# A change to a kernel

A Trainium2 kernel in raw Bass. Each change is traced through the code before it is run; then its result is given, and at the end why.

## The inputs

From the reference program:

~~~python
kernel_name = 'mk_recurrent_d2_jaxref_r8_7e8f4d'
~~~

The reference program's inputs, by name, type and shape:

~~~text
L0_attn_hs: float32 [4, 1024, 128]
L0_attn_ln1_g: float32 [128]
L0_attn_ln1_b: float32 [128]
L0_attn_ln2_g: float32 [128]
L0_attn_ln2_b: float32 [128]
L0_attn_ca_sub_w: float32 [2, 384, 128]
L0_attn_ca_Wl_w: float32 [1, 2]
L0_attn_ca_W_w: float32 [384, 128]
L0_attn_ca_B_w: float32 [384, 128]
L0_attn_ca_sub_b: float32 [2, 384]
L0_attn_ca_Wl_b: float32 [1, 2]
L0_attn_ca_W_b: float32 [384]
L0_attn_ca_B_b: float32 [384]
L0_attn_cp_sub_w: float32 [2, 128, 128]
L0_attn_cp_Wl_w: float32 [1, 2]
L0_attn_cp_W_w: float32 [128, 128]
L0_attn_cp_B_w: float32 [128, 128]
L0_attn_cp_sub_b: float32 [2, 128]
L0_attn_cp_Wl_b: float32 [1, 2]
L0_attn_cp_W_b: float32 [128]
L0_attn_cp_B_b: float32 [128]
L0_attn_cf_sub_w: float32 [2, 512, 128]
L0_attn_cf_Wl_w: float32 [1, 2]
L0_attn_cf_W_w: float32 [512, 128]
L0_attn_cf_B_w: float32 [512, 128]
L0_attn_cf_sub_b: float32 [2, 512]
L0_attn_cf_Wl_b: float32 [1, 2]
L0_attn_cf_W_b: float32 [512]
L0_attn_cf_B_b: float32 [512]
L0_attn_cm_sub_w: float32 [2, 128, 512]
L0_attn_cm_Wl_w: float32 [1, 2]
L0_attn_cm_W_w: float32 [128, 512]
L0_attn_cm_B_w: float32 [128, 512]
L0_attn_cm_sub_b: float32 [2, 128]
L0_attn_cm_Wl_b: float32 [1, 2]
L0_attn_cm_W_b: float32 [128]
L0_attn_cm_B_b: float32 [128]
L0_ffn_cn_w1: float32 [128, 128]
L0_ffn_cn_b1: float32 [128]
L0_ffn_cn_w2: float32 [128, 64]
L0_ffn_cn_b2: float32 [64]
L0_ffn_cn_w3: float32 [64, 32]
L0_ffn_cn_b3: float32 [32]
L0_ffn_cn_w4: float32 [32, 1]
L0_ffn_cn_b4: float32 [1]
L0_ffn_gc_w1: float32 [128, 64]
L0_ffn_gc_b1: float32 [64]
L0_ffn_gc_w2: float32 [64, 32]
L0_ffn_gc_b2: float32 [32]
L0_ffn_gc_w3: float32 [32, 1]
L0_ffn_gc_b3: float32 [1]
L0_ffn_adaptive_range: float32 [1]
L1_attn_Wq: float32 [128, 128]
L1_attn_Wk: float32 [128, 128]
L1_attn_Wv: float32 [128, 128]
L1_attn_Wo: float32 [128, 128]
L1_ffn_w1s: float32 [128, 512]
L1_ffn_w2s: float32 [128, 512]
L1_ffn_w3s: float32 [512, 128]
L1_ffn_W1: float32 [8, 128, 512]
L1_ffn_W2: float32 [8, 128, 512]
L1_ffn_W3: float32 [8, 512, 128]
L1_ffn_Wg: float32 [128, 8]
~~~

## The kernel

This version passes the check below. Parts that the changes do not touch are left out, as marked.

~~~python
from contextlib import ExitStack
import concourse.bass as bass
from concourse import mybir
ALU = mybir.AluOpType
ACT = mybir.ActivationFunctionType
AX = mybir.AxisListType
F32 = mybir.dt.float32
BF16 = mybir.dt.bfloat16
P = 128
B, S, D = 4, 1024, 128
T = B * S
NT = T // P
TPB = S // P
CH = 512
NC = T // CH
H, HD = 16, 8
PAIRS = B * H // 2
INTER = 512
NI = INTER // P
NE = 8
# ... lines 21 to 32 left out
def after(engine, semaphore, count):
    if isinstance(count, int) and count <= 0:
        return
    engine.wait_ge(semaphore, count)
# ... lines 37 to 42 left out
def normalise(v, src, out, work, s, tiles, n):
    at = slice(tiles[0], tiles[-1] + 1)
    v.wait_ge(s.std, n + 1)
    v.reciprocal(work.rstd[:, at], work.std[:, at]).then_inc(s.rstd, 1)
    v.wait_ge(s.rstd, n + 1)
    for t in tiles:
        v.tensor_scalar(out[:, t, :], src[:, t, :], work.mv[:, t, 0:1], work.rstd[:, t:t + 1],
                        ALU.subtract, ALU.mult).then_inc(s.out, 1)
# ... lines 51 to 58 left out
def layer_norm_scalar(act, k, work, s, tiles):
    at = slice(tiles[0], tiles[-1] + 1)
    act.wait_ge(s.mv, tiles[-1] + 1)
    act.activation(work.std[:, at], work.mv[:, at, 1], ACT.Sqrt, bias=k.eps[:, 0:1]).then_inc(s.std, 1)
# ... lines 63 to 82 left out
def stage_weights(nc, sem, io, k):
    with ExitStack() as ctx:
        sb = lambda n, s, d=F32: ctx.enter_context(nc.sbuf_tensor(n, s, d))
        gs = {n: sb(f"gen_{n}", [P, GEN]) for n in ("s0", "s1", "W", "B")}
# ... lines 87 to 94 left out
        h = k.hs
        s0, s1 = layer_norm_names(sem, "n0"), layer_norm_names(sem, "n1")
        xn_turned, h_turned, xn_out, h_out = (sem(n) for n in ("xn_turned", "h_turned", "xn_out", "h_out"))
        lin = {n: {m: io[f"L0_attn_{n}_{m}"] for m in ("sub_w", "Wl_w", "W_w", "B_w", "sub_b", "Wl_b", "W_b", "B_b")}
# ... lines 99 to 101 left out
        for g in ("s0", "s1", "W", "B"):
            for n, at, cols in (("ca", W_CA, 3), ("cp", W_CP, 1), ("cf", W_CF, 4)):
                src = lin[n]["sub_w"][int(g[1])] if g[0] == "s" else lin[n][g + "_w"]
                loads.append((gs[g][:, at:at + cols * P].rearrange("p (c i) -> p c i", i=P),
                              src.rearrange("(c p) i -> p c i", p=P)))
            src = lin["cm"]["sub_w"][int(g[1])] if g[0] == "s" else lin["cm"][g + "_w"]
            loads.append((gs[g][:, W_CM:W_CM + INTER], src))
            for n, at, cols in (("ca", C_CA, 3), ("cp", C_CP, 1), ("cf", C_CF, 4), ("cm", C_CM, 1)):
                src = lin[n]["sub_b"][int(g[1])] if g[0] == "s" else lin[n][g + "_b"]
                loads.append((gs[g][:, at:at + cols], src.rearrange("(c p) -> p c", p=P)))
            for n, at, lo in (("ca", R_V, 256), ("cp", R_CP, 0), ("cm", R_CM, 0)):
                src = lin[n]["sub_b"][int(g[1])] if g[0] == "s" else lin[n][g + "_b"]
                loads.append((gs[g][:, at:at + P], src[lo:lo + P].partition_broadcast(P)))
# ... lines 115 to 117 left out
        for j, n in enumerate(("Wq", "Wk", "Wv", "Wo")):
            loads.append((l1w[:, j, :], io["L1_attn_" + n]))
        parts = [(W_CA, 384, 0), (W_CP, P, 2), (W_CF, 512, 4), (W_CM, 512, 6), (C_CA, 3, 8), (C_CP, 1, 10),
                 (C_CF, 4, 12), (C_CM, 1, 14), (R_V, P, 8), (R_CP, P, 10), (R_CM, P, 14)]
        xv = tokens(io["L0_attn_hs"])
        ln_cols = [(k.ln_cols[:, j:j + 1], io["L0_attn_" + n].rearrange("(p a) -> p a", a=1))
                   for j, n in enumerate(("ln1_g", "ln1_b", "ln2_g", "ln2_b"))]
        loads += ln_cols
        with nc.Block() as block:
# ... lines 127 to 133 left out
            def _(act):
                act.wait_ge(consts, 10)
                for w, s in ((w0, s0), (w1, s1)):
# ... lines 137 to 142 left out
                act.dma_start(k.xs_dram.rearrange("(i p) d -> p i d", p=P),
                              empty[:, :].unsqueeze(1).broadcast_to([P, BLOCKS, D])).then_inc(k.rows_cleared, 16)
                act.wait_ge(blended, 2 * len(parts))
                act.activation(gen[:, :], gen[:, :], ACT.Tanh).then_inc(squashed, 1)
# ... lines 147 to 150 left out
            def _(pool):
# ... lines 152 to 168 left out
                for lo, at, sign in ((64, 0, 1.0), (96, 32, -1.0), (0, 64, -1.0), (32, 96, 1.0)):
                    pool.wait_ge(consts, n)
                    t = k.perm[lo:lo + 32, at:at + 32]
# ... lines 172 to 183 left out
            def _(v):
                layer_norm_vector(v, k.x, k.xn, w0, s0, lambda n: v.wait_ge(k.x_loaded[n], 16))
                layer_norm_vector(v, k.xn, h, w1, s1, lambda n: v.wait_ge(s0.out, TPB * (n + 1)))
                v.wait_ge(loaded, 16 * len(loads))
                for c in range(NC):
                    v.wait_ge(h_turned, 4 * c + 4)
                    v.tensor_scalar(k.hT[:, c * CH:(c + 1) * CH], k.ps[:, 2 + c % 2, :], k.ln_cols[:, 0:1],
                                    k.ln_cols[:, 1:2], ALU.mult, ALU.add).then_inc(h_out, 1)
                for n, (at, cols, w) in enumerate(parts):
                    v.tensor_scalar(gen[:, at:at + cols], gs["s0"][:, at:at + cols], wl[:, w:w + 1], None,
                                    ALU.mult).then_inc(blended, 1)
                v.wait_ge(blended, len(parts))
                for n, (at, cols, w) in enumerate(parts):
                    v.scalar_tensor_tensor(out=gen[:, at:at + cols], in0=gs["s1"][:, at:at + cols],
                                           scalar=wl[:, w + 1:w + 2], in1=gen[:, at:at + cols],
                                           op0=ALU.mult, op1=ALU.add).then_inc(blended, 1)
                v.wait_ge(squashed, 1)
                v.tensor_tensor(gen[:, :], gen[:, :], gs["W"][:, :], ALU.mult).then_inc(scaled, 1)
                v.wait_ge(scaled, 1)
                v.tensor_tensor(gen[:, :], gen[:, :], gs["B"][:, :], ALU.add).then_inc(scaled, 1)
# ... lines 204 to 210 left out
            def _(pe):
                pe.wait_ge(consts, 10)
                turn_tensor(pe, k, k.xn, lambda t: pe.wait_ge(s0.out, t + 1), 0, xn_out, xn_turned)
                turn_tensor(pe, k, h, lambda t: pe.wait_ge(s1.out, t + 1), 2, h_out, h_turned)
# ... lines 215 to 229 left out
def stage_qkv(nc, sem, k):
    with ExitStack() as ctx:
        sb = lambda n, s, d=F32: ctx.enter_context(nc.sbuf_tensor(n, s, d))
# ... lines 233 to 241 left out
        with nc.Block() as block:
# ... lines 243 to 253 left out
            def parts(i, c):
                b, at = c // 2, (c % 2) * CH
                return [part[i][:, b % 2, j, at:at + CH] for j in range(3)]
# ... lines 257 to 294 left out
            def _(v):
                v.memset(k.v_rows[:, :, :, :, :, :], 1.0).then_inc(v_ones, 1)
                v.wait_ge(v_ones, 1)
                def v_rows(c):
                    v.wait_ge(v_proj, 4 * c + 4)
                    for t in range(4 * c, 4 * c + 4):
                        v.tensor_tensor(k.v_rows[:, t // TPB, :, t % TPB, :, 0:HD],
# ... lines 302 to 304 left out
                                        ALU.add).then_inc(v_out, 1)
# ... lines 306 to 326 left out
def stage_attention0(nc, sem, k):
    with ExitStack() as ctx:
        sb = lambda n, s, d=F32: ctx.enter_context(nc.sbuf_tensor(n, s, d))
# ... lines 330 to 361 left out
        with nc.Block() as block:
# ... lines 363 to 408 left out
            def _(pool):
# ... lines 410 to 414 left out
                def parts(r, j):
# ... lines 416 to 420 left out
                    pool.tensor_tensor(part[0], nmax[i][:, :, :], zero[:, :, :], ALU.add).then_inc(split, 1)
# ... lines 422 to 424 left out
                    pool.tensor_tensor(part[1], nrest[i][:, :, :], zero[:, :, :], ALU.add).then_inc(split, 1)
# ... lines 426 to 485 left out
            def _(act):
                def run(r, j):
                    p = r * 4 + j
                    for e in range(4 * GROUPS):
# ... lines 490 to 493 left out
                        act.activation(probs[:, e % 8, 0:n], k.ps[:, 4 + e % 3, 0:n], ACT.Exp,
                                       scale=float(HD) ** -0.5).then_inc(exped, 1)
# ... lines 496 to 562 left out
def stage_gate0(nc, sem, io, k):
    with ExitStack() as ctx:
        sb = lambda n, s, d=F32: ctx.enter_context(nc.sbuf_tensor(n, s, d))
# ... lines 566 to 574 left out
        th, move = sb("th", [P, 2, CH]), sb("move", [P, 2, CH])
# ... lines 576 to 580 left out
        name = lambda n: io["L0_ffn_" + n]
# ... lines 582 to 592 left out
        a1_out, a2_out, a3_out, th_out, twisted, moved, stepped, coupled = (
            sem(f"g_{n}") for n in ("a1", "a2", "a3", "th", "twisted", "moved", "stepped", "coupled"))
        QUADS = CYCLES * NC // 4
        chunk = lambda m: slice(m % NC * CH, (m % NC + 1) * CH)
        twist_bank = lambda m: 3 if m % 2 else 7
        with nc.Block() as block:
# ... lines 599 to 619 left out
            def _(pool):
                pool.memset(w3[:, :], 0.0).then_inc(zeroed, 1)
                pool.memset(w4w[:, :, :], 0.0).then_inc(zeroed, 1)
                for c in range(NC):
                    at = slice(4 * c, 4 * c + 4)
                    pool.tensor_tensor(k.hs[:, at, :], k.xn[:, at, :],
                                       k.bias_rows[:, P:2 * P].unsqueeze(1).broadcast_to([P, 4, D]), ALU.add)\
                        .then_inc(begun, 1)
                pool.wait_ge(begun, NC)
                for m in range(4 * QUADS):
                    pool.wait_ge(moved, m + 1)
                    pool.tensor_tensor(k.xnT[:, chunk(m)], k.xnT[:, chunk(m)], move[:, m % 2, :], ALU.add)\
                        .then_inc(stepped, 1)
                    if m % NC == NC - 1 and m > NC:
                        for b in range(m // NC * 2 - 2, m // NC * 2):
                            at = slice(b * S, (b + 1) * S)
                            pool.wait_ge(in_o[b], 32)
                            pool.tensor_tensor(even[:, at], even[:, at], odd[:, at], ALU.add).then_inc(joined, 1)
            @block.vector
            def _(v):
                v.tensor_reduce(mean[:, :], k.xnT[:, :].rearrange("p (b s) -> p b s", s=S), AX.X, ALU.add).then_inc(small, 1)
                v.wait_ge(small, 1)
                v.tensor_scalar(mean[:, :], mean[:, :], 1.0 / S, None, ALU.mult).then_inc(small, 1)
                v.wait_ge(loaded, 16 * (len(pre) + len(blocks)))
                v.wait_ge(zeroed, 2)
                v.tensor_scalar(u3w[:, :], k.ones_row[0:32, :], u3[:, 0:1], None, ALU.mult).then_inc(small, 1)
                v.tensor_scalar(half_b4[:, :], b4[:, :], 0.5, None, ALU.mult).then_inc(small, 1)
                for i in range(4):
                    rows = slice(32 * i, 32 * i + 32)
                    v.tensor_scalar(w4w[rows, i, :], k.ones_row[rows, :], w4[rows, 0:1], None, ALU.mult).then_inc(small, 1)
                v.tensor_scalar(c1[:, :], rng[:, :], 0.3, None, ALU.mult).then_inc(coef, 1)
                v.wait_ge(gl_act, 3)
                v.tensor_scalar(c0[:, :], gf[:, :], 1.4, 0.3 - 1.0, ALU.mult, ALU.add).then_inc(coef, 1)
                v.wait_ge(coef, 2)
                v.tensor_scalar(c0[:, :], c0[:, :], rng[:, 0:1], 0.1, ALU.mult, ALU.add).then_inc(coef, 1)
                v.wait_ge(coef, 3)
                v.wait_ge(in_sums, 32)
                v.tensor_tensor(sums[:, 0, :], sums[:, 0, :], sums[:, 1, :], ALU.add).then_inc(total, 1)
                v.wait_ge(total, 1)
                v.reciprocal(rsum[:, :], sums[:, 0, :]).then_inc(inverse, 1)
                for m in range(4 * QUADS):
                    b = m % NC // (NC // B)
                    v.wait_ge(th_out, m + 1)
                    v.tensor_scalar(th[:, m % 2, :], th[:, m % 2, :], c1[:, 0:1], c0[:, b:b + 1], ALU.mult, ALU.add)\
# ... lines 664 to 667 left out
                    v.tensor_tensor(move[:, m % 2, :], th[:, m % 2, :], k.ps[:, twist_bank(m), :], ALU.mult).then_inc(moved, 1)
                v.wait_ge(in_over, 64)
                for b in range(B):
                    at = slice(b * S, (b + 1) * S)
                    v.wait_ge(joined, b + 1)
                    v.tensor_tensor(even[:, at], even[:, at], over[:, at], ALU.mult).then_inc(normed, 1)
                v.wait_ge(normed, B)
            @block.scalar
            def _(act):
                act.wait_ge(small, 8)
                for src, dst, b, f, rows, n in ((2, g1, d1, ACT.Gelu, 64, 1), (3, g2, d2, ACT.Gelu, 32, 2),
                                                (4, gf, d3, ACT.Sigmoid, P, 3)):
# ... lines 680 to 687 left out
                for n in range(QUADS):
# ... lines 689 to 697 left out
                    for m in range(4 * n, 4 * n + 4):
                        act.wait_ge(mm4, m + 1)
                        after(act, moved, m - 1)
                        act.activation(th[:, m % 2, :], k.ps[:, 5 + m % 2, :], ACT.Tanh, bias=half_b4[:, 0:1], scale=0.5)\
                           .then_inc(th_out, 1)
            @block.tensor
            def _(pe):
# ... lines 705 to 721 left out
                for n in range(QUADS):
# ... lines 723 to 739 left out
                    for m in range(4 * n, 4 * n + 4):
                        pe.wait_ge(a3_out, n + 1)
                        after(pe, th_out, m - 1)
# ... lines 743 to 745 left out
def stage_mlp(nc, sem, k):
    with ExitStack() as ctx:
        sb = lambda n, s, d=F32: ctx.enter_context(nc.sbuf_tensor(n, s, d))
        sig, silu = sb("m_sig", [P, 2, CH]), sb("m_silu", [P, NC, CH])
        w, w3 = layer_norm_work(sb, "n2"), layer_norm_work(sb, "n3")
        s, s3 = layer_norm_names(sem, "n2"), layer_norm_names(sem, "n3")
        rows, hT = sb("h2_rows", [P, NT, D]), sb("h2T", [P, 2, CH])
        mid = sb("mid", [P, 2, NI, CH])
        gate_turned, sig_out, gated, proj, joined, turned, hT_out, up, act_out, down, summed, biased, weighed, added = (
            sem(f"m_{n}") for n in ("gate_turned", "sig", "gated", "proj", "joined", "turned", "hT", "up", "act", "down",
                                    "summed", "biased", "weighed", "added"))
# ... lines 757 to 759 left out
        as_rows = lambda ap: ap.rearrange("p (t d) -> p t d", d=D)
        GROUPS2 = [range(8 * g, 8 * g + 8) for g in range(4)]
        GROUPS3 = [range(0, NT - 8), range(NT - 8, NT)]
        with nc.Block() as block:
            @block.tensor
            def _(pe):
# ... lines 766 to 771 left out
                def raise_(c):
                    pe.wait_ge(hT_out, c + 1)
                    for i in range(NI):
                        n = NI * c + i
                        if n == 0:
                            pe.wait_ge(gated, NC)
                        after(pe, act_out, n - 3)
                        pe.matmul(k.ps[:, 2 + n % 4, :], k.wT[:, W_CF + i * P:W_CF + (i + 1) * P],
                                  hT[:, c % 2, :], start=True, stop=True).then_inc(up, 1)
                def lower(c):
                    pe.wait_ge(act_out, NI * c + NI)
                    after(pe, summed, c - 1)
                    if c == 0:
                        pe.wait_ge(joined, NC)
                    for t in range(4):
                        for i in range(NI):
                            mm = pe.matmul(k.ps[:, 6 + c % 2, t * P:(t + 1) * P], mid[:, c % 2, i, t * P:(t + 1) * P],
                                           k.wT[:, W_CM + i * P:W_CM + (i + 1) * P], start=(i == 0), stop=(i == NI - 1))
                    mm.then_inc(down, 1)
# ... lines 791 to 798 left out
                for c in range(NC):
                    after(pe, gated, c - 3)
# ... lines 801 to 823 left out
            def _(act):
                def turn_out(c):
                    act.wait_ge(turned, c + 1)
                    after(act, up, NI * (c - 1))
                    act.activation(hT[:, c % 2, :], k.ps[:, c % 2, :], ACT.Identity, bias=k.ln_cols[:, 3:4],
                                   scale=k.ln_cols[:, 2:3]).then_inc(hT_out, 1)
                for c in range(NC):
                    act.wait_ge(gate_turned, c + 1)
                    after(act, gated, c - 1)
                    act.activation(sig[:, c % 2, :], k.ps[:, 2 + c % 4, :], ACT.Sigmoid).then_inc(sig_out, 1)
# ... lines 834 to 836 left out
                for c in range(NC):
                    if c + 1 < NC:
                        turn_out(c + 1)
                    for i in range(NI):
                        n = NI * c + i
                        act.wait_ge(up, n + 1)
                        after(act, down, c - 1)
                        act.activation(mid[:, c % 2, i, :], k.ps[:, 2 + n % 4, :], ACT.Gelu_apprx_tanh,
                                       bias=k.bias_cols[:, 4 + i:5 + i]).then_inc(act_out, 1)
                for group in GROUPS3:
                    layer_norm_scalar(act, k, w3, s3, group)
                for c in range(NC):
                    act.wait_ge(turned3, c + 1)
                    act.copy(k.xnT[:, c * CH:(c + 1) * CH], k.ps[:, c % 2, :]).then_inc(xnT_out, 1)
            @block.vector
            def _(v):
                for c in range(NC):
                    v.wait_ge(sig_out, c + 1)
                    v.tensor_tensor(silu[:, c, :], sig[:, c % 2, :], k.ps[:, 2 + c % 4, :], ALU.mult).then_inc(gated, 1)
                    v.wait_ge(proj, c + 1)
                    v.tensor_tensor(chunk(k.hs, c), chunk(k.hs, c), as_rows(k.ps[:, 6 + c % 2, :]), ALU.add).then_inc(joined, 1)
                for g, group in enumerate(GROUPS2):
                    v.wait_ge(joined, 2 * g + 2)
                    moments(v, k.hs, w, s, group)
                    if g:
                        normalise(v, k.hs, rows, w, s, GROUPS2[g - 1], g - 1)
                normalise(v, k.hs, rows, w, s, GROUPS2[-1], 3)
                for c in range(NC):
                    v.wait_ge(down, c + 1)
                    v.wait_ge(s.out, 4 * c + 4)
                    v.tensor_tensor(chunk(k.hs, c), chunk(k.hs, c), as_rows(k.ps[:, 6 + c % 2, :]), ALU.add).then_inc(summed, 1)
                    if c >= 2:
                        v.wait_ge(added, c - 1)
                        moments(v, k.x, w3, s3, tiles(c - 2))
                normalise(v, k.x, k.xn, w3, s3, GROUPS3[0], 0)
                for c in range(NC - 2, NC):
                    v.wait_ge(added, c + 1)
                    moments(v, k.x, w3, s3, tiles(c))
                normalise(v, k.x, k.xn, w3, s3, GROUPS3[1], 1)
            @block.gpsimd
            def _(pool):
                for c in range(NC):
                    pool.wait_ge(summed, c + 1)
                    pool.tensor_tensor(chunk(k.hs, c), chunk(k.hs, c),
                                       k.bias_rows[:, 2 * P:3 * P].unsqueeze(1).broadcast_to([P, 4, D]), ALU.add)\
                        .then_inc(biased, 1)
                    pool.wait_ge(biased, c + 1)
                    pool.tensor_tensor(chunk(k.hs, c), as_rows(silu[:, c, :]), chunk(k.hs, c), ALU.mult).then_inc(weighed, 1)
                    pool.wait_ge(weighed, c + 1)
                    pool.tensor_tensor(chunk(k.x, c), chunk(k.x, c), chunk(k.hs, c), ALU.add).then_inc(added, 1)
BLOCKS = 40
UNROLL = 4
def stage_route(nc, sem, io, k):
    with ExitStack() as ctx:
        sb = lambda n, s, d=F32: ctx.enter_context(nc.sbuf_tensor(n, s, d))
        big = lambda n: sb(n, [P, NT, NE])
        wg = sb("wg", [P, NE])
        logit, onehot, total, sum_a, sum_b = (big(n) for n in ("logit", "onehot", "total", "sum_a", "sum_b"))
        best = sb("best", [P, NT])
        index = sb("index", [P, NE])
        steps = sb("steps", [P, NT])
        blocks = sb("blocks", [P, BLOCKS])
        over = sb("over", [P, NE, NT])
        nb, cum_a, cum_b = sb("nb", [P, NE]), sb("cum_a", [P, NE]), sb("cum_b", [P, NE])
        before, every = sb("before", [P, P]), sb("every", [P, P])
        beyond, chosen = sb("beyond", [1, BLOCKS, NE]), sb("chosen", [1, BLOCKS])
        place_f = sb("place_f", [P, NT])
        wg_in, made0, made, scored, prefixed, placed = (sem(f"r_{n}") for n in ("wg_in", "made0", "made", "scored", "prefixed", "placed"))
        step = sem("r_step")
        qk, qk_out, vv, v_out = (sem(f"l_{n}") for n in ("qk", "qk_out", "v", "v_out"))
        with nc.Block() as block:
# ... lines 908 to 913 stand in the diff
                    sp.dma_start(k.W3[:, e, :, :], io["L1_ffn_W3"][e].rearrange("(c p) d -> p c d", p=P))\
                      .then_inc(k.experts_in, 16)
            @block.gpsimd
            def _(pool):
                pool.iota(index[:, :], pattern=[[-1, NE]], base=NE, channel_multiplier=0,
                          allow_small_or_imprecise_dtypes=True).then_inc(made, 1)
                pool.iota(steps[:, :], pattern=[[P, NT]], base=0, channel_multiplier=0,
                          allow_small_or_imprecise_dtypes=True).then_inc(made, 1)
                pool.iota(blocks[:, :], pattern=[[1, BLOCKS]], base=0, channel_multiplier=0,
                          allow_small_or_imprecise_dtypes=True).then_inc(made, 1)
                pool.memset(every[:, :], 1.0).then_inc(made, 1)
                pool.memset(before[:, :], 1.0).then_inc(made0, 1)
                pool.wait_ge(made0, 1)
                pool.affine_select(out=before[:, :], in_=before[:, :], compare_op=ALU.is_gt, fill=0.0, base=0,
                                   pattern=[[1, P]], channel_multiplier=-1).then_inc(made, 1)
            @block.tensor
            def _(pe):
                pe.wait_ge(wg_in, 16)
                for t in range(NT):
                    pe.matmul(k.ps[:, 6, t * NE:(t + 1) * NE], k.xnT[:, t * P:(t + 1) * P], wg[:, :], start=True,
                              stop=True).then_inc(scored, 1)
                for c in range(NC):
                    for i in range(2):
                        after(pe, qk_out, 2 * (c - 1) + i)
                        pe.matmul(k.ps[:, 2 * (c % 2) + i, :], k.wT[:, 1536 + i * P:1536 + (i + 1) * P],
                                  k.xnT[:, c * CH:(c + 1) * CH], start=True, stop=True).then_inc(qk, 1)
                    after(pe, v_out, c - 1)
                    for t in range(4 * c, 4 * c + 4):
                        mm = pe.matmul(k.ps[:, 4 + c % 2, (t % 4) * P:(t % 4 + 1) * P], k.xnT[:, t * P:(t + 1) * P],
                                       k.wT[:, 1536 + 2 * P:1536 + 3 * P], start=True, stop=True)
                    mm.then_inc(vv, 1)
                    if c == 2:
                        pe.wait_ge(made, 5)
                        pe.wait_ge(step, 6)
                        hot = onehot[:, :, :].rearrange("p t e -> p (t e)")
                        pe.matmul(k.ps[:, 7, 0:NT * NE], before[:, :], hot, start=True, stop=True).then_inc(prefixed, 1)
                        pe.matmul(k.ps[:, 7, NT * NE:2 * NT * NE], every[:, :], hot, start=True, stop=True)\
                          .then_inc(prefixed, 1)
            @block.scalar
            def _(act):
                for c in range(NC):
                    for i, dst in enumerate((k.qT, k.kT)):
                        act.wait_ge(qk, 2 * c + i + 1)
                        act.copy(dst[:, c * CH:(c + 1) * CH], k.ps[:, 2 * (c % 2) + i, :]).then_inc(qk_out, 1)
                    act.wait_ge(vv, c + 1)
                    act.copy(k.vr[:, 4 * c:4 * c + 4, :], k.ps[:, 4 + c % 2, :].rearrange("p (t d) -> p t d", d=D))\
                       .then_inc(v_out, 1)
            @block.vector
            def _(v):
                n = [0]
                def done(instruction):
                    instruction.then_inc(step, 1)
                    n[0] += 1
                    v.wait_ge(step, n[0])
                def wide(ap, at):
                    return ap.unsqueeze(at).broadcast_to([P, NT, NE])
                v.wait_ge(scored, NT)
                done(v.tensor_copy(logit[:, :, :], k.ps[:, 6, 0:NT * NE].rearrange("p (t e) -> p t e", e=NE)))
                done(v.tensor_reduce(best[:, :], logit[:, :, :], AX.X, ALU.max))
                done(v.tensor_tensor(logit[:, :, :], logit[:, :, :], wide(best[:, :], 2), ALU.is_equal))
                v.wait_ge(made, 5)
                done(v.tensor_tensor(logit[:, :, :], logit[:, :, :], wide(index[:, :], 1), ALU.mult))
# ... lines 976 to 978 left out
                done(v.tensor_copy(total[:, :, :], k.ps[:, 7, NT * NE:2 * NT * NE].rearrange("p (t e) -> p t e", e=NE)))
                src, dst, by = total, sum_a, 1
                while by < NT:
                    done(v.tensor_copy(dst[:, 0:by, :], src[:, 0:by, :]))
                    done(v.tensor_tensor(dst[:, by:NT, :], src[:, by:NT, :], src[:, 0:NT - by, :], ALU.add))
                    src, dst, by = dst, sum_b if dst is sum_a else sum_a, 2 * by
                upto, rank = src, dst
                done(v.tensor_tensor(over[:, :, :], upto[:, NT - 1, :].unsqueeze(2).broadcast_to([P, NE, NT]),
                                     steps[:, :].unsqueeze(1).broadcast_to([P, NE, NT]), ALU.is_gt))
                done(v.tensor_reduce(nb[:, :], over[:, :, :], AX.X, ALU.add))
                src, dst, by = nb, cum_a, 1
                while by < NE:
                    done(v.tensor_copy(dst[:, 0:by], src[:, 0:by]))
                    done(v.tensor_tensor(dst[:, by:NE], src[:, by:NE], src[:, 0:NE - by], ALU.add))
# ... lines 993 to 995 left out
                done(v.tensor_tensor(rank[:, :, :], rank[:, :, :],
                                     k.ps[:, 7, 0:NT * NE].rearrange("p (t e) -> p t e", e=NE), ALU.add))
                done(v.tensor_tensor(starts[:, :], ends[:, :], nb[:, :], ALU.subtract))
                done(v.tensor_scalar(starts[:, :], starts[:, :], float(P), None, ALU.mult))
                done(v.tensor_tensor(rank[:, :, :], rank[:, :, :], wide(starts[:, :], 1), ALU.add))
                done(v.tensor_tensor(rank[:, :, :], rank[:, :, :], onehot[:, :, :], ALU.mult))
                done(v.tensor_reduce(place_f[:, :], rank[:, :, :], AX.X, ALU.add))
                v.tensor_copy(k.place[:, :], place_f[:, :]).then_inc(placed, 1)
                done(v.tensor_tensor(beyond[:, :, :], blocks[0:1, :].unsqueeze(2).broadcast_to([1, BLOCKS, NE]),
                                     ends[0:1, :].unsqueeze(1).broadcast_to([1, BLOCKS, NE]), ALU.is_ge))
                done(v.tensor_reduce(chosen[:, :], beyond[:, :, :], AX.X, ALU.add))
                v.tensor_scalar(k.block_expert[:, :], chosen[:, :], float(NE - 1), None, ALU.min).then_inc(placed, 1)
def stage_attention1(nc, sem, k):
    with ExitStack() as ctx:
        sb = lambda n, s, d=F32: ctx.enter_context(nc.sbuf_tensor(n, s, d))
# ... lines 1011 to 1018 left out
        SC = float(D) ** -0.5
# ... lines 1020 to 1024 left out
        with nc.Block() as block:
# ... lines 1026 to 1080 left out
            def _(v):
                for t in range(NT):
# ... lines 1083 to 1087 left out
                    v.tensor_scalar(bias[:, t:t + 1], nmax[:, t:t + 1], SC, None, ALU.mult).then_inc(biased, 1)
# ... lines 1089 to 1091 left out
                    v.tensor_scalar(probs[:, t % 2, 0:n], probs[:, t % 2, 0:n], inv[:, t:t + 1], None, ALU.mult)\
                     .then_inc(normed, 1)
                    if t:
                        v.wait_ge(last, t)
                        v.tensor_copy(k.hs[:, t - 1, :], k.ps[:, 7, 0:P]).then_inc(last_out, 1)
                v.wait_ge(last, NT)
                v.tensor_copy(k.hs[:, NT - 1, :], k.ps[:, 7, 0:P]).then_inc(last_out, 1)
            @block.scalar
            def _(act):
# ... lines 1101 to 1105 left out
                for t in range(NT):
# ... lines 1107 to 1109 left out
                    act.activation(probs[:, t % 2, 0:m], k.ps[:, 2 * (t % 2):2 * (t % 2) + 2, :].rearrange("p a n -> p (a n)")[:, 0:m],
                                   ACT.Exp, bias=bias[:, t:t + 1], scale=SC, accum_out=sums[:, t:t + 1]).then_inc(exped, 1)
                    if t:
                        pv_copy(t - 1)
                    while n < len(turns) and turns[n][0] == t:
                        _, a, mm = turns[n]
                        act.wait_ge(turned, n + 1)
                        after(act, pv, t - 1)
                        act.copy(probsT[:, t % 2, a * P:(a + mm) * P], k.ps[:, 4 + n % 2, 0:mm * P]).then_inc(turned_out, 1)
                        n += 1
                pv_copy(NT - 1)
def stage_experts(nc, sem, io, k, out):
    with ExitStack() as ctx:
        sb = lambda n, s, d=F32: ctx.enter_context(nc.sbuf_tensor(n, s, d))
        xb = [sb(f"xb{i}", [P, D]) for i in range(UNROLL)]
        xT, gel, hid, hidT = (sb("b_" + n, [P, 2, w]) for n, w in (("xT", P), ("gel", CH), ("hid", CH), ("hidT", CH)))
        yb = sb("b_y", [P, 2, D])
        x_in = [sem(f"b_x_in{i}") for i in range(UNROLL)]
        stored = [sem(f"b_stored{i}") for i in range(2)]
        turned, xT_out, up, gel_out, hid_out, hid_turned, hidT_out, down, y_out = (
            sem(f"b_{n}") for n in ("turned", "xT", "up", "gelu", "hid", "hid_turned", "hidT", "down", "y"))
        LAST = BLOCKS // UNROLL
        def steps(engine, step):
            for j in range(UNROLL):
                step(0, j)
            with engine.Fori(1, LAST - 1) as r:
                for j in range(UNROLL):
                    step(r, j)
            for j in range(UNROLL):
                step(LAST - 1, j)
            for j in range(2):
                step(LAST, j)
        def has(r, j, ahead=0):
            if not isinstance(r, int):
                return True
            return 0 <= UNROLL * r + j + ahead < BLOCKS
        with nc.Block() as block:
            @block.sync
            def _(sp):
                sp.wait_ge(k.scattered, 16 * NT)
                def load(r, j):
                    i = r * UNROLL + j
                    after(sp, turned, i - 3)
                    sp.dma_start(xb[j % UNROLL][:, :], k.xs_dram.rearrange("(i p) d -> i p d", p=P)[bass.ds(i, 1)]
                                 .rearrange("i p d -> (i p) d")).then_inc(x_in[j % UNROLL], 16)
                load(0, 0)
                load(0, 1)
                def step(r, j):
                    i = r * UNROLL + j
                    if has(r, j, 2):
                        load(r, j + 2)
                    if has(r, j, -2):
                        sp.wait_ge(y_out, i - 1)
                        sp.dma_start(k.ys_dram.rearrange("(i p) d -> i p d", p=P)[bass.ds(i - 2, 1)]
                                     .rearrange("i p d -> (i p) d"), yb[:, j % 2, :]).then_inc(stored[j % 2], 16)
                steps(sp, step)
                for n in range(2):
                    sp.wait_ge(stored[n], 16 * (BLOCKS // 2))
            @block.tensor
            def _(pe):
                def turn_rows(r, j):
                    i = r * UNROLL + j
                    r, j = r + j // UNROLL, j % UNROLL
# ... lines 1173 to 1179 stand in the diff
                    if has(r, j, 1):
                        turn_rows(r, j + 1)
                    if has(r, j):
                        e = pe.value_load(k.block_expert[0:1, bass.ds(i, 1)], min_val=0, max_val=NE - 1)
                        pe.wait_ge(xT_out, i + 1)
                        after(pe, hid_out, i - 1)
                        for half, w in ((0, k.W1), (2, k.W2)):
                            mm = pe.matmul(k.ps[:, half + j % 2, :], xT[:, j % 2, :],
                                           w[:, bass.ds(e, 1), :].rearrange("p e n -> p (e n)"), start=True, stop=True)
                        mm.then_inc(up, 1)
                    if has(r, j, -1):
                        pe.wait_ge(hid_out, i)
                        after(pe, hidT_out, i - 2)
                        o = (j - 1) % 2
                        for n in range(NI):
                            mm = pe.transpose(k.ps[:, 4 + o, n * P:(n + 1) * P], hid[:, o, n * P:(n + 1) * P], k.ident[:, :])
                        mm.then_inc(hid_turned, 1)
                    if has(r, j, -2):
                        o = j % 2
                        before = pe.value_load(k.block_expert[0:1, bass.ds(i - 2, 1)], min_val=0, max_val=NE - 1)
                        pe.wait_ge(hidT_out, i - 1)
                        after(pe, y_out, i - 2)
                        for n in range(NI):
                            mm = pe.matmul(k.ps[:, 6, 0:P], hidT[:, o, n * P:(n + 1) * P],
                                           k.W3[:, bass.ds(before, 1), n, :].rearrange("p e n -> p (e n)"),
                                           start=(n == 0), stop=(n == NI - 1))
                        mm.then_inc(down, 1)
                steps(pe, step)
            @block.scalar
            def _(act):
                def step(r, j):
                    i = r * UNROLL + j
                    if has(r, j):
                        act.wait_ge(up, i + 1)
                        after(act, hid_out, i - 1)
                        act.activation(gel[:, j % 2, :], k.ps[:, j % 2, :], ACT.Gelu).then_inc(gel_out, 1)
                    if has(r, j, -1):
                        o = (j - 1) % 2
                        act.wait_ge(hid_turned, i)
                        after(act, down, i - 2)
                        act.copy(hidT[:, o, :], k.ps[:, 4 + o, :]).then_inc(hidT_out, 1)
                steps(act, step)
            @block.vector
            def _(v):
                def rows_out(r, j):
                    i = r * UNROLL + j
                    v.wait_ge(turned, i + 1)
                    after(v, up, i - 1)
                    v.tensor_copy(xT[:, j % 2, :], k.ps[:, 7, 0:P]).then_inc(xT_out, 1)
                rows_out(0, 0)
                def step(r, j):
                    i = r * UNROLL + j
                    if has(r, j, 1):
                        rows_out(r, j + 1)
                    if has(r, j):
                        v.wait_ge(gel_out, i + 1)
                        after(v, hid_turned, i - 1)
                        v.tensor_tensor(hid[:, j % 2, :], gel[:, j % 2, :], k.ps[:, 2 + j % 2, :], ALU.mult).then_inc(hid_out, 1)
                    if has(r, j, -2):
                        v.wait_ge(down, i - 1)
                        if not (isinstance(r, int) and r == 0):
                            v.wait_ge(stored[j % 2], r * 32 + 16 * (j // 2 - 1))
                        v.tensor_copy(yb[:, j % 2, :], k.ps[:, 6, 0:P]).then_inc(y_out, 1)
# ... lines 1243 to 1254 stand in the diff
        with nc.Block() as block:
            @block.gpsimd
            def _(pool):
                for t in range(NT):
# ... lines 1259 to 1269 stand in the diff
                sp.wait_ge(sent, 16 * NC)
            @block.tensor
            def _(pe):
                def lower(u):
                    c, i = u // NI, u % NI
                    pe.wait_ge(hid_out, u + 1)
                    if i == 0:
                        after(pe, summed, c - 1)
                    for t in range(4):
# ... lines 1279 to 1285 stand in the diff
                    for b, w in ((2 * (u % 3), W1), (2 * (u % 3) + 1, W2)):
                        mm = pe.matmul(k.ps[:, b, :], w[:, i * P:(i + 1) * P], k.xnT[:, c * CH:(c + 1) * CH],
                                       start=True, stop=True)
                    mm.then_inc(up, 1)
                    if u >= 2:
                        lower(u - 2)
                lower(U - 2)
# ... lines 1293 to 1306 stand in the diff
                    v.wait_ge(down, NI * (c + 1))
# ... lines 1308 to 1332 stand in the diff
        sem = lambda n: ctx.enter_context(nc.semaphore(n))
        k = Names()
        k.x, k.xn, k.hs = (sb(n, [P, NT, D]) for n in ("x", "xn", "hs"))
        k.xnT = sb("xnT", [P, T])
        k.wT = sb("wT", [P, 2048])
        k.ln_cols = sb("ln_cols", [P, 4])
        k.bias_cols, k.bias_rows = sb("bias_cols", [P, 9]), sb("bias_rows", [P, 3 * P])
        k.ident, k.identb = sb("ident", [P, P]), sb("identb", [P, P], BF16)
        k.mask, k.maskT = sb("mask", [P, P], BF16), sb("maskT", [P, P], BF16)
        k.perm, k.empty = sb("perm", [P, P]), sb("empty", [P, D])
        k.eps, k.ones_row = sb("eps", [P, 1]), sb("ones_row", [P, P])
        k.ps = ctx.enter_context(nc.psum_tensor("ps", [P, 8, CH], F32))
        k.x_loaded = [sem(f"x_loaded{q}") for q in range(4)]
        dram = lambda n, s, d=F32: nc.dram_tensor(n, s, d, kind="Internal").ap()
        k.split_dram = [dram(f"split{i}", [PAIRS, 2, QROWS, S], BF16) for i in range(2)]
        k.o_dram = [dram(f"o{i}", [2 * PAIRS, HD + 1, S]) for i in range(2)]
        k.r_dram = dram("r", [2 * PAIRS, S])
        k.xs_dram, k.ys_dram = dram("sorted_x", [BLOCKS * P, D]), dram("sorted_y", [BLOCKS * P, D])
        k.place = sb("place", [P, NT], mybir.dt.uint32)
        k.block_expert = sb("block_expert", [1, BLOCKS], mybir.dt.int32)
        k.rows_cleared, k.scattered, k.experts_in = sem("rows_cleared"), sem("scattered"), sem("experts_in")
        early = []
        def sem_early(name):
            early.append(nc.alloc_semaphore(name=name))
            return early[-1]
        with ExitStack() as heads:
            k.v_rows = heads.enter_context(nc.sbuf_tensor("v_rows", [P, B, H // 2, TPB, 2, HD + 1], F32))
            k.v_pairs = k.v_rows[:, :, :, :, :, :].rearrange("p b a t h d -> p (b a) t h d")
            k.Q, k.K = ([heads.enter_context(nc.sbuf_tensor(f"{n}{i}", [P, 2, S], BF16)) for i in range(4)] for n in "qk")
            k.V = [heads.enter_context(nc.sbuf_tensor(f"v{i}", [P, TPB, 2, HD + 1], F32)) for i in range(4)]
            k.pair_loaded = [sem_early(f"a_loaded{i}") for i in range(4)]
            k.part = [heads.enter_context(nc.sbuf_tensor(f"part{i}", [P, 2, 3, S], BF16)) for i in range(2)]
            with ExitStack() as turned:
                k.hT = turned.enter_context(nc.sbuf_tensor("hT", [P, T], F32))
                stage_weights(nc, sem_early, io, k)
                stage_qkv(nc, sem_early, k)
            stage_attention0(nc, sem_early, k)
        nc.clear_and_free_semaphores(early)
        nc.all_engine_barrier()
        with ExitStack() as heads:
            k.heads_out = heads.enter_context(nc.sbuf_tensor("heads_out", [P, T], F32))
            stage_gate0(nc, sem, io, k)
            stage_mlp(nc, sem, k)
# ... lines 1376 to 1381 stand in the diff
                stage_route(nc, sem, io, k)
                stage_attention1(nc, sem, k)
            k.hs2 = k.xn[:, :, :].rearrange("p (c t) d -> p c (t d)", t=4)
            stage_experts(nc, sem, io, k, out)
_INS = (["L0_attn_hs"] + [f"L0_attn_ln{i}_{n}" for i in (1, 2) for n in "gb"]
        + [f"L0_attn_{c}_{n}" for c in ("ca", "cp", "cf", "cm")
           for n in ("sub_w", "Wl_w", "W_w", "B_w", "sub_b", "Wl_b", "W_b", "B_b")]
        + [f"L0_ffn_cn_{n}{i}" for i in range(1, 5) for n in "wb"] + [f"L0_ffn_gc_{n}{i}" for i in range(1, 4) for n in "wb"]
        + ["L0_ffn_adaptive_range", "L1_attn_Wq", "L1_attn_Wk", "L1_attn_Wv", "L1_attn_Wo", "L1_ffn_w1s", "L1_ffn_w2s",
           "L1_ffn_w3s", "L1_ffn_W1", "L1_ffn_W2", "L1_ffn_W3", "L1_ffn_Wg"])
def kernel(**inputs):
    import numpy as _np
    import concourse.bacc as _bacc
    from concourse import mybir as _mybir
    from concourse.bass_utils import run_bass_kernel_spmd as _run
    nc = _bacc.Bacc("TRN2", target_bir_lowering=False, num_devices=1)
    arrays, io = {}, {}
    for name in _INS:
        a = _np.ascontiguousarray(inputs[name])
        arrays[f"in_{name}_dram"] = a
        io[name] = nc.dram_tensor(f"in_{name}_dram", a.shape, _mybir.dt.from_np(a.dtype), kind="ExternalInput").ap()
    out = nc.dram_tensor("out_0_dram", (B, S, D), F32, kind="ExternalOutput").ap()
    with nc.allow_non_contiguous_dma(reason="bias columns and the choices, a few thousand elements"):
        build(nc, io, out)
    r = _run(nc, [arrays], core_ids=[0])
    return r.results[0]["out_0_dram"]
~~~

## The check

Each version is built for the chip and then run in the instruction-level simulator with its race detector on. The run must end, and the outputs must be finite and agree with the reference within bounds. A version can fail by a data race, a semaphore race, a deadlock, NaN or inf, wrong values, a read of memory that it has not written, or a refusal by the build. The simulator fills memory that was never written with NaN and refuses most reads of bytes that still belong to an earlier tile.

## Change 1, to the kernel above

~~~diff
--- before.py
+++ after.py
@@ -908,6 +908,9 @@
             @block.sync
             def _(sp):
                 sp.dma_start(wg[:, :], io["L1_ffn_Wg"]).then_inc(wg_in, 16)
+                sp.dma_start(k.W1s[:, :], io["L1_ffn_w1s"]).then_inc(k.experts_in, 16)
+                sp.dma_start(k.W2s[:, :], io["L1_ffn_w2s"]).then_inc(k.experts_in, 16)
+                sp.dma_start(k.W3s[:, :, :], io["L1_ffn_w3s"].rearrange("(c p) d -> p c d", p=P)).then_inc(k.experts_in, 16)
                 for e in range(NE):
                     sp.dma_start(k.W1[:, e, :], io["L1_ffn_W1"][e]).then_inc(k.experts_in, 16)
                     sp.dma_start(k.W2[:, e, :], io["L1_ffn_W2"][e]).then_inc(k.experts_in, 16)
@@ -1173,7 +1176,7 @@
                     pe.wait_ge(x_in[j], (r + 1) * 16)
                     after(pe, xT_out, i)
                     pe.transpose(k.ps[:, 7, 0:P], xb[j][:, :], k.ident[:, :]).then_inc(turned, 1)
-                pe.wait_ge(k.experts_in, 16 * 3 * NE)
+                pe.wait_ge(k.experts_in, 16 * 3 * (NE + 1))
                 turn_rows(0, 0)
                 def step(r, j):
                     i = r * UNROLL + j
@@ -1243,12 +1246,12 @@
                 steps(v, step)
     with ExitStack() as ctx:
         sb = lambda n, s, d=F32: ctx.enter_context(nc.sbuf_tensor(n, s, d))
-        W1, W2, W3 = sb("W1s", [P, INTER]), sb("W2s", [P, INTER]), sb("W3s", [P, NI, D])
+        W1, W2, W3 = k.W1s, k.W2s, k.W3s
         gel, hid = sb("s_gel", [P, 3, CH]), sb("s_hid", [P, 3, CH])
-        y, sig = sb("s_y", [P, 2, CH]), sb("s_sig", [P, 2, CH])
+        y, th = sb("s_y", [P, 2, CH]), sb("s_th", [P, 2, CH])
         yr = sb("yr", [P, NT, D])
-        w_in, up, gel_out, hid_out, down, summed, sig_out, gated, weighed, added, sent = (
-            sem(f"s_{n}") for n in ("w_in", "up", "gelu", "hid", "down", "summed", "sig", "gated", "weighed", "added", "sent"))
+        up, gel_out, hid_out, down, summed, th_out, gated, weighed, added, sent = (
+            sem(f"s_{n}") for n in ("up", "gelu", "hid", "down", "summed", "th", "gated", "weighed", "added", "sent"))
         gathered = [sem(f"s_gathered{c}") for c in range(NC)]
         U = NC * NI
         ov = tokens(out)
@@ -1259,11 +1262,12 @@
                     pool.indirect_dma_start(yr[:, t, :], None, k.ys_dram[:, :],
                                             bass.IndirectOffsetOnAxis(ap=k.place[:, t:t + 1], axis=0))\
                         .then_inc(gathered[t // 4], 16)
+                for c in range(NC):
+                    pool.wait_ge(weighed, c + 1)
+                    pool.tensor_tensor(k.x[:, 4 * c:4 * c + 4, :], k.x[:, 4 * c:4 * c + 4, :],
+                                       y[:, c % 2, :].rearrange("p (t d) -> p t d", d=D), ALU.add).then_inc(added, 1)
             @block.sync
             def _(sp):
-                sp.dma_start(W1[:, :], io["L1_ffn_w1s"]).then_inc(w_in, 16)
-                sp.dma_start(W2[:, :], io["L1_ffn_w2s"]).then_inc(w_in, 16)
-                sp.dma_start(W3[:, :, :], io["L1_ffn_w3s"].rearrange("(c p) d -> p c d", p=P)).then_inc(w_in, 16)
                 for c in range(NC):
                     sp.wait_ge(added, c + 1)
                     sp.dma_start(ov[:, 4 * c:4 * c + 4, :], k.x[:, 4 * c:4 * c + 4, :]).then_inc(sent, 16)
@@ -1279,7 +1283,6 @@
                         mm = pe.matmul(k.ps[:, 6 + c % 2, t * P:(t + 1) * P], hid[:, u % 3, t * P:(t + 1) * P],
                                        W3[:, i, :], start=(i == 0 and t == 0), stop=True, skip_group_check=True)
                     mm.then_inc(down, 1)
-                pe.wait_ge(w_in, 48)
                 for u in range(U):
                     c, i = u // NI, u % NI
                     after(pe, hid_out, u - 2)
@@ -1293,14 +1296,17 @@
                 lower(U - 1)
             @block.scalar
             def _(act):
+                def half_tanh(c):
+                    act.wait_ge(summed, c + 1)
+                    after(act, gated, c - 1)
+                    act.activation(th[:, c % 2, :], k.hs2[:, c, :], ACT.Tanh, scale=0.5).then_inc(th_out, 1)
                 for u in range(U):
                     act.wait_ge(up, u + 1)
                     after(act, hid_out, u - 2)
                     act.activation(gel[:, u % 3, :], k.ps[:, 2 * (u % 3), :], ACT.Gelu).then_inc(gel_out, 1)
-                for c in range(NC):
-                    act.wait_ge(summed, c + 1)
-                    after(act, gated, c - 1)
-                    act.activation(sig[:, c % 2, :], k.hs2[:, c, :], ACT.Sigmoid).then_inc(sig_out, 1)
+                    if u > NI and u % NI == 1:
+                        half_tanh(u // NI - 1)
+                half_tanh(NC - 1)
             @block.vector
             def _(v):
                 def total(c):
@@ -1308,25 +1314,27 @@
                     v.wait_ge(gathered[c], 64)
                     v.tensor_tensor(k.hs2[:, c, :], k.ps[:, 6 + c % 2, :],
                                     yr[:, 4 * c:4 * c + 4, :].rearrange("p t d -> p (t d)"), ALU.add).then_inc(summed, 1)
+                def gate(c):
+                    at = slice(4 * c, 4 * c + 4)
+                    v.wait_ge(th_out, c + 1)
+                    after(v, added, c - 1)
+                    v.scalar_tensor_tensor(out=y[:, c % 2, :], in0=th[:, c % 2, :], scalar=1.0, in1=k.hs2[:, c, :],
+                                           op0=ALU.add, op1=ALU.mult).then_inc(gated, 1)
+                    v.wait_ge(gated, c + 1)
+                    v.scalar_tensor_tensor(out=y[:, c % 2, :], in0=y[:, c % 2, :], scalar=0.5,
+                                           in1=k.hs[:, at, :].rearrange("p t d -> p (t d)"),
+                                           op0=ALU.mult, op1=ALU.mult).then_inc(weighed, 1)
                 for u in range(U):
                     v.wait_ge(gel_out, u + 1)
                     after(v, down, u - 2)
                     v.tensor_tensor(hid[:, u % 3, :], gel[:, u % 3, :], k.ps[:, 2 * (u % 3) + 1, :], ALU.mult)\
                      .then_inc(hid_out, 1)
-                    if u >= NI and u % NI == 3:
+                    if u > NI and u % NI == 0:
                         total(u // NI - 1)
+                    if u > NI and u % NI == 2:
+                        gate(u // NI - 1)
                 total(NC - 1)
-                for c in range(NC):
-                    at = slice(4 * c, 4 * c + 4)
-                    s1 = k.hs[:, at, :].rearrange("p t d -> p (t d)")
-                    xr = k.x[:, at, :].rearrange("p t d -> p (t d)")
-                    v.wait_ge(summed, NC)
-                    v.tensor_tensor(y[:, c % 2, :], k.hs2[:, c, :], s1, ALU.mult).then_inc(weighed, 1)
-                    v.wait_ge(weighed, c + 1)
-                    v.wait_ge(sig_out, c + 1)
-                    v.tensor_tensor(y[:, c % 2, :], y[:, c % 2, :], sig[:, c % 2, :], ALU.mult).then_inc(gated, 1)
-                    v.wait_ge(gated, c + 1)
-                    v.tensor_tensor(xr, xr, y[:, c % 2, :], ALU.add).then_inc(added, 1)
+                gate(NC - 1)
 def build(nc, io, out):
     with ExitStack() as ctx:
         sb = lambda n, s, d=F32: ctx.enter_context(nc.sbuf_tensor(n, s, d))
@@ -1376,6 +1384,8 @@
         with ExitStack() as experts:
             k.W1, k.W2 = (experts.enter_context(nc.sbuf_tensor(n, [P, NE, INTER], F32)) for n in ("W1", "W2"))
             k.W3 = experts.enter_context(nc.sbuf_tensor("W3", [P, NE, NI, D], F32))
+            k.W1s, k.W2s = (experts.enter_context(nc.sbuf_tensor(n, [P, INTER], F32)) for n in ("W1s", "W2s"))
+            k.W3s = experts.enter_context(nc.sbuf_tensor("W3s", [P, NI, D], F32))
             with ExitStack() as heads:
                 k.qT, k.kT = (heads.enter_context(nc.sbuf_tensor(n, [P, T], F32)) for n in ("qT", "kT"))
                 k.vr = heads.enter_context(nc.sbuf_tensor("vr", [P, NT, D], F32))
~~~

### Trace

1. The hunks in order.
 - `stage_route`, sync: three DMAs into `k.W1s`, `k.W2s` and `k.W3s`, each adding 16 to `k.experts_in`.
 - Experts PE: the wait on `k.experts_in` goes from `16*3*NE` to `16*3*(NE+1)`.
 - Final block buffers: `W1, W2, W3` alias the new tensors, `sig` becomes `th`, and semaphore `w_in` goes.
 - Final pool: a new loop adds `y[:, c%2]` into `k.x`, waits on `weighed` and increments `added`.
 - Final sync: the three weight loads are removed.
 - Final PE: `pe.wait_ge(w_in, 48)` is removed.
 - Final scalar: `half_tanh(c)` is interleaved in the `u` loop (waits `summed` and `gated`, increments `th_out`).
 - Final vector: `total` moves to another trip, `gate(c)` is new, and the old tail loop is removed.
 - `build`: `W1s`, `W2s` and `W3s` are allocated inside `experts`.

2. Weights: who writes them before PE reads? The new DMAs fill `[P, 512]`, `[P, 512]` and `[P, 4, 128]`. The expert loop issues 3 × 8 = 24 DMAs, so with these there are 27, and 27 × 16 = 432. The PE wait is 16 × 3 × 9 = 432, the full total, so it cannot pass with one DMA partly landed; the Trainium skill's DMA page says only the full count means that all the data has landed. PE waits for it in the first experts block and reads `W1s` later on the same engine. The removed `w_in` wait is covered.

3. Space. The new tensors are 2048 × 3 = 6 KiB per partition, now live during route and attention1. Visible there: `x`, `xn`, `hs` and `xnT` take 64 KiB, `wT` 8, small tensors about 5, expert weights 48 + 6, and `qT`, `kT`, `vr` 48, making about 179 KiB. Attention1's tensors come on top, and their lines are left out; `probs` and `probsT` suggest roughly 16 KiB. The usable size is about 208 KiB by the Trainium skill's SBUF page, so nothing printed points to an overflow. In the final block the sum is 77 + 54 + `gel` 6, `hid` 6, `y` 4, `th` 4, `yr` 16, about 167 KiB.

4. Operands. `gate` uses `scalar_tensor_tensor` on vector, with `th`, `k.hs2`, `y` and `k.hs`, all SBUF and all `[P, 512]` per chunk. The pool add reads `k.x` and `y`, both SBUF, so the ban on PSUM for that engine is not touched. Algebra: `(tanh(x/2)+1)*x*0.5` equals `x*sigmoid(x)`, and the second instruction multiplies by `hs`. The values match the old form.

5. Does `y[:, c%2]` get overwritten while pool reads it? `gate(c)` has `after(v, added, c - 1)`, which means the add for chunk c-2 has completed. The second vector instruction reads `y` after `v.wait_ge(gated, c + 1)`. Pool waits `weighed >= c + 1`. Sync sends chunk c after `added >= c + 1`. For `th[:, c%2]`, scalar waits `gated >= c - 1`, which covers the read of chunk c-2. These slots are ordered.

6. PE banks. Banks `2*(u%3)` and the next one are reused from u-3, and `after(pe, hid_out, u - 2)` covers that. `lower(u)` writes bank 6 + c%2 with `after(pe, summed, c - 1)` when i is 0. For c = 2 that needs `summed >= 1`, meant to say that chunk 0 has been read. Whether that count says so depends on the order of the `total` calls.

7. Which trips call `total`? NI = 512 // 128 = 4, NC = 8, U = 32. The new condition is `if u > NI and u % NI == 0: total(u // NI - 1)`.
 - u = 0: 0 > 4 is false.
 - u = 4: 4 > 4 is false, so no call.
 - u = 8: true, `total(1)`.
 - u = 12: `total(2)`; u = 28, the last such trip: `total(6)`.
 - After the loop: `total(7)`.
 `total(0)` has no call. The old condition `u >= NI and u % NI == 3` gave u = 7 for chunk 0 and u = 31 for chunk 6, so every chunk was covered.

8. Which trips call the others? `half_tanh` under `u > NI and u % NI == 1`: u = 5 gives chunk 0, 9 gives chunk 1, 29 gives chunk 6, then 7 after the loop. `gate` under `u % NI == 2`: u = 6 gives chunk 0, 30 gives chunk 6, then 7. Both cover chunk 0. With remainders 1 and 2, `u > NI` does not exclude the first wanted trip; with remainder 0 it does.

9. Does a late `summed` increment rescue the wait? At u = 5 scalar issues the gelu, making `gel_out` 6, and enters `half_tanh(0)`: `act.wait_ge(summed, 1)`. The only increment of `summed` is in `total`. Vector runs u = 5 on `gel_out >= 6`, with `down >= 3`. PE supplies that: its trip u = 4 does `lower(2)`, needing `hid_out >= 3`. Vector then reaches u = 6 and executes `v.wait_ge(gel_out, 7)`. That increment comes from scalar's trip u = 6, which stands behind the `summed` wait. Vector's first `total` is at u = 8, behind the `gel_out` wait. Scalar waits for vector and vector for scalar.

10. Could another engine break the cycle? PE neither increments `summed` nor `gel_out`. It stops at u = 8 on `hid_out >= 6` at the latest or in a `lower` that needs a later `hid_out`. Pool finishes issuing its gathers and waits for `weighed >= 1`, which `gate(0)` would raise; sync waits for `added >= 1`. Nothing outside the pair can advance it.

11. Do values or memory fail first? Up to this point only vector's `hid` writes for u = 0 to 5, scalar's gelus and PE's matmuls have run in the final block, all with the ordering of step 6; `summed` is not yet needed by `lower` for c of 0 or 1. The skipped chunk 0 would give wrong sums and stale reads of `k.hs2` later, but `half_tanh(0)` never gets past its wait. The stop is on every schedule.

12. Weighing. The moved loads, space, new operands and double buffers hold as far as printed. The missing `total(0)` leaves `summed` at 0 when scalar needs 1, closing a cycle between scalar at u = 5 and vector at u = 6. The forecast is a hang in the last block; an earlier unseen space refusal is the only smaller doubt.

Verdict before the run: it deadlocks (chance of passing: 2 in 100).

### Result

The version deadlocked.

~~~text
DeadlockException: Deadlock detected!
simulate(): machine quiescent with 49 timeline(s) still parked — deadlock:
  core 0 I-10286: parked on SemWait { wait: SyncWait { sync_type: semaphore, id: 208, ant_name: Some("s_weighed"), wait_mode: sem_ge_imm, wait_value: Some(1), wait_reg: None }, receive_overhead_ns: 35 }
  core 0 I-10304: parked on SemWait { wait: SyncWait { sync_type: semaphore, id: 209, ant_name: Some("s_added"), wait_mode: sem_ge_imm, wait_value: Some(1), wait_reg: None }, receive_overhead_ns: 0 }
  core 0 I-10377: parked on SemWait { wait: SyncWait { sync_type: semaphore, id: 203, ant_name: Some("s_hid"), wait_mode: sem_ge_imm, wait_value: Some(7), wait_reg: None }, receive_overhead_ns: 29 }
[cut]
~~~

## Trying a fix

Steps 7 and 9 found this. `s_weighed` and `s_added` are parked at 1; `s_hid` at 7 fits PE in `lower(6)`. The message is cut before any wait on `s_summed`. The repair must call `total(0)` at u = 4, before `half_tanh(0)`; the other two guards already include chunk 0.

~~~diff
--- before.py
+++ after.py
@@ -1330,5 +1330,5 @@
                     v.tensor_tensor(hid[:, u % 3, :], gel[:, u % 3, :], k.ps[:, 2 * (u % 3) + 1, :], ALU.mult)\
                      .then_inc(hid_out, 1)
-                    if u > NI and u % NI == 0:
+                    if u >= NI and u % NI == 0:
                         total(u // NI - 1)
                     if u > NI and u % NI == 2:
~~~

At u = 4 vector has raised `hid_out` to 5 and waits for `down` >= 4. PE trip 5 needs `hid_out` >= 3 and its `lower(3)` needs 4, so that wait ends and `summed` reaches 1. Chunks 1 to 7 follow the same pattern. The remaining doubt is a race or wrong value in the new gate, scalar and pool pipeline that the hang hid; the printed waits order its slots. Chance of passing: 93 in 100.

The patched version passed the check.

The run confirms that one guard was the whole fault behind the hang and that no race or wrong value lay hidden behind it; the patched version was not run on a chip. The patch cures the fault and gives up nothing of the change, and it adds no wait beyond those inside the call of `total(0)`. By reading, calling `total` at `u % NI == 1` under `u > NI` would serve as well, since vector reaches u = 5; that was not tried. So "must call `total(0)` at u = 4" was too strict: with `half_tanh(0)` at scalar's u = 5, the call must come before vector's `gel_out` wait at u = 6.

## Why change 1 failed

The deciding rule comes from the code: a wait whose only increment stands behind it never passes. Before the change two things protected these lines. The old guard called `total` for chunk 0, and scalar waited on `summed` in a loop after its `u` loop, so no `gel_out` increment stood behind that wait. The second kept out only this cycle: with the new guard in the old code, `summed` would end at 7 and the old tail's waits for 8 would hang. The waits are real semaphore waits, so a chip would hang too (not run).

The trace in hindsight. Step 7 decided it by listing the trips that call `total`; step 9 closed the cycle. Step 10 left two places open for PE. The first, `hid_out >= 6` at u = 8, does not hold it, since vector completes u = 0 to 5. The second, a `lower` that needs a later `hid_out`, is right. Step 11 is false where it says that only vector's, scalar's and PE's work has run in the final block: pool issues its gathers too, as step 10 says, though this does not touch the cycle. Step 3 guessed attention1's tensors at 16 KiB, since the lines that allocate them are left out; the run got past the build, and the patched version passed, so the space doubt is settled. The wrong sums named in step 11 come from the same missing `total(0)`, which the patched version calls.

To carry over. When a tail loop is folded into a main loop under trip guards, list for each guard the first and last chunk it handles: `u > NI` loses chunk 0 with remainder 0 but not with remainder 1 or 2. Then check, for each wait that was moved forward, that its increment is made and that the producer needs nothing which the waiting engine supplies only after the wait.
